# A change to a kernel

A Trainium2 kernel in raw Bass. Each change is traced through the code before it is run; then its result is given, and at the end why.

## The inputs

From the reference program:

~~~python
kernel_name = 'mk_perceiver_d1_seqx_r4_1a2707'
~~~

The reference program's inputs, by name, type and shape:

~~~text
x: float32 [4, 256, 256]
ctx_768: float32 [4, 4096, 192]
L0_xattn_wq: float32 [256, 256]
L0_xattn_bq: float32 [256]
L0_xattn_wk: float32 [256, 192]
L0_xattn_bk: float32 [256]
L0_xattn_wv: float32 [256, 192]
L0_xattn_bv: float32 [256]
L0_xattn_wo: float32 [256, 256]
L0_xattn_bo: float32 [256]
L0_attn_w_qkv: float32 [256, 768]
L0_attn_b_qkv: float32 [768]
L0_attn_w_out: float32 [256, 256]
L0_attn_b_out: float32 [256]
L0_ffn_Wr: float32 [256, 16]
L0_ffn_br: float32 [16]
L0_ffn_W1: float32 [16, 256, 1024]
L0_ffn_b1: float32 [16, 1024]
L0_ffn_W2: float32 [16, 1024, 256]
L0_ffn_b2: float32 [16, 256]
~~~

## The kernel

This version passes the check below. Parts that the changes do not touch are left out, as marked.

~~~python
from contextlib import ExitStack
import numpy as np
import concourse.bass as bass
from concourse import mybir
F32 = mybir.dt.float32
BF16 = mybir.dt.bfloat16
U32 = mybir.dt.uint32
I32 = mybir.dt.int32
ACT = mybir.ActivationFunctionType
# ... lines 10 to 15 stand in the diff
TOK = BATCH * SEQ
TT = TOK // P
KE = EMB // P
KC = CTX // 2
GH = 4
GROUPS = BATCH * HEADS // GH
NG = HEADS // GH
KT = KV // P
CH = 512
NCH = KV // CH
VW = HD + 1
SLOTS = 6
K_PART = (0, 0, 0, 1, 1, 2)
Q_PART = (0, 1, 2, 0, 1, 0)
STK = SLOTS * HD
# ... lines 31 to 36 stand in the diff
HC = HID // P
SLOT_TILES = NSEL * TOK // P + BANKS - 1
class Counter:
    def __init__(self, sem):
        self.sem, self.value = sem, 0
def build(nc, a, out, scratch):
    ctx = ExitStack()
    with ctx:
        def counter(name):
            return Counter(ctx.enter_context(nc.semaphore(name)))
        queue = {n: [] for n in ("pe", "act", "dve", "pool", "sp")}
        waited = {n: {} for n in queue}
        every = []
        def put(engine, make, sem, after=(), by=1):
            waits = []
            for c, v in after:
                if waited[engine].get(c, 0) < v:
                    waited[engine][c] = v
                    waits.append((c.sem, v))
            if sem is not None:
                sem.value += by
                if sem not in every:
                    every.append(sem)
            queue[engine].append((waits, make, sem.sem if sem else None, by))
            return (sem, sem.value) if sem else None
        def dma(engine, dst, src, sem, after=()):
# ... lines 63 to 76 stand in the diff
                v = v.rearrange("p (a b) -> p a b", a=shape[0])
            elif len(shape) == 3:
# ... lines 79 to 84 stand in the diff
        identf = carve((P,))
        identb = carve((P,), BF16)
        lsel = carve((P,))
        stats = carve((TT, 6))
        mv = carve((TT, 2))
# ... lines 90 to 96 stand in the diff
        dve_ln = counter("dve_ln")
        pe_lnT = counter("pe_lnT")
        act_lnT = counter("act_lnT")
        act_ln = counter("act_ln")
        dma("sp", x, a["x"], ld_const)
# ... lines 102 to 108 stand in the diff
            for i in range(TT):
                t2 = put("dve", lambda e, i=i: e.bn_aggr(mv[:, i, :], stats[:, i, :]), dve_ln, [t])
            var = rtmp[:, 0, :]
            t = put("dve", lambda e: e.tensor_scalar_add(var, mv[:, :, 1], EPS), dve_ln, [t2])
            t = put("act", lambda e: e.activation(rstd, var, ACT.Ln), act_ln, [t])
            t = put("act", lambda e: e.activation(rstd, rstd, ACT.Exp, scale=-0.5), act_ln, [t])
            sq = rtmp[:, 1, :]
            for _ in range(2):
                t = put("dve", lambda e: e.tensor_tensor(sq, rstd, rstd, ALU.mult), dve_ln, [t])
# ... lines 118 to 128 stand in the diff
                    dst = bank(banks[n % 2])
# ... lines 130 to 149 stand in the diff
        wv = carve((2, EMB))
        wo = carve((NG, EMB))
        bk = carve((KE,))
        bv = carve((NG,))
        bq = carve((KE,))
        part_max = carve((GH * 2, NCH))
        neg_max = carve((GH * 2,))
        neg_rest = carve((GH * 2,))
        neg_parts = carve((3, GH * 2), BF16)
        keep_top, top[0] = top[0], setup_at
        xn1 = carve((TT, EMB))
        xT1 = carve((KE, TOK))
        wq = carve((KE, EMB))
        qf = carve((KE, TOK))
# ... lines 164 to 171 stand in the diff
        for dst, src in ((wk, "wkT"), (wv, "wvT")):
            dma("sp", dst[0:KC], a[src], ld_w)
# ... lines 174 to 228 stand in the diff
        exp_done = []
        pv_done = []
        max_used = [None, None]
        n_max = [0]
        pieces_read = [[]]
        pieces_ready = {}
        val_written = {}
# ... lines 236 to 257 stand in the diff
                    t = dma("sp", kstack[g % 3][s * HD:(s + 1) * HD, h], pieces[row:row + HD, K_PART[s]],
                            ld_k[g % 3], after)
            k_ready[g] = t
# ... lines 261 to 267 stand in the diff
                                                      start=(k == 0), stop=(k == 1)),
                        pe_proj, opt(t_in, t_w, x_free[0]))
            ctx_used[i] = t
            sl = slice(c * CH, (c + 1) * CH)
            hi = pieces[:, 0, sl]
            t_hi = put("act", lambda e: e.activation(hi, dst, ACT.Identity, bias=bk[:, m:m + 1]), act_hi,
                       [t] + pieces_read[0])
            r = rest[c % 2]
# ... lines 276 to 282 stand in the diff
            pieces_ready[mt] = [t_hi, t]
        rest_used = [None, None]
# ... lines 285 to 291 stand in the diff
                t = put("pe", lambda e, k=k: e.matmul(dst, ctx_in[i][0:KC, k, j * P:(j + 1) * P], wv[0:KC, k],
                                                      start=(k == 0), stop=(k == 1)),
                        pe_proj, opt(t_in, t_w, x_free[0]))
            if j == CH // P - 1:
                ctx_used[i] = t
            old = pv_done[(b * NG - 1) * KT + t_] if b else None
            x_free[0] = val_written[b, t_] = put("act", lambda e: e.activation(
                vals[:, t_].rearrange("p (h w) -> p h w", w=VW)[:, :, 0:HD],
                dst.rearrange("p (h w) -> p h w", w=HD), ACT.Copy), act_val, opt(t, old, t_vones))
        def max_task(g, n):
            hq, c = divmod(n, NCH)
            h, qt = divmod(hq, 2)
            i = n_max[0] % 2
            n_max[0] += 1
# ... lines 306 to 312 stand in the diff
            t = put("dve", lambda e: e.tensor_reduce(neg_max, part_max, AX_X, ALU.max, negate=True), dve_neg,
                    [max_used[0], max_used[1]])
            t = put("dve", lambda e: e.tensor_copy(neg_parts[:, 0], neg_max), dve_neg, [t, (pe_end, pe_end.value)])
            t = put("dve", lambda e: e.tensor_tensor(neg_rest, neg_max, neg_parts[:, 0], ALU.subtract), dve_neg, [t])
            t = put("dve", lambda e: e.tensor_copy(neg_parts[:, 1], neg_rest), dve_neg, [t])
            t = put("dve", lambda e: e.tensor_tensor(neg_parts[:, 2], neg_rest, neg_parts[:, 1], ALU.subtract),
                    dve_neg, [t])
            both = bank(M_BANKS[0], 2)
            for hq in range(GH * 2):
                t2 = put("pe", lambda e, hq=hq: e.matmul(both[STK:ROWS, hq * P:(hq + 1) * P], neg_parts[:, :, hq],
                                                         identb, start=True, stop=True),
                         pe_end, [t, max_used[0], max_used[1], t_identb])
            t = put("dve", lambda e: e.tensor_copy(qstack[g % 3][STK:ROWS].rearrange("p h t -> p (h t)"),
                                                   both[STK:ROWS]), dve_neg, [t2])
            max_used[0] = max_used[1] = neg_ready[g] = t
# ... lines 328 to 341 stand in the diff
            w = opt(exp_done[n], val_written[b, t_], o_read[0], t_vones)
            for j in range(GH):
# ... lines 344 to 366 stand in the diff
            for hg in range(NG):
                t = put("pe", lambda e, hg=hg: e.matmul(xb, o_norm[:, hg, qt * P:(qt + 1) * P], w[:, hg],
                                                        start=(hg == 0), stop=(hg == NG - 1)),
                        pe_out, opt(norm_done[NG - 1], x_free[0]))
            i = b * (SEQ // P) + qt
            x_free[0] = put("dve", lambda e: e.tensor_tensor(x[:, i], xb, x[:, i], ALU.add), dve_end, [t])
        def finish_tasks(g):
            b, hg = divmod(g, NG)
            todo = {1: lambda: end_norm(hg, bv)}
            if hg == NG - 1:
                todo[3] = lambda: out_project(b, 0, wo)
                todo[4] = lambda: out_project(b, 1, wo)
            return todo
        MAXES = GH * 2 * NCH
        for s in range(-2, GROUPS + 1):
# ... lines 382 to 410 stand in the diff
        top[0] = kept
        xn2 = carve((TT, EMB))
        xT2 = carve((KE, TOK))
        wqkv = carve((KE, 3 * EMB))
        wo2 = carve((NG, EMB))
        bqkv = carve((2 * KE,))
        bv2 = carve((NG,))
        bo2 = carve((EMB,))
        wmask = carve((2, WIN))
        hmask = carve((P // HD,))
        q2 = carve((KE, TOK))
# ... lines 422 to 430 stand in the diff
        for dst, src in ((wqkv, "w_qkv"), (wo2, "w_out"), (bqkv, "b_qk"), (bv2, "b_v"), (bo2, "b_out"),
# ... lines 432 to 440 stand in the diff
                       [t_wb, (dve_ln, dve_ln.value)])
        free = [None, None]
        n = 0
        for m in range(2 * KE):
            for half in range(2):
                dst = bank(2 + n % 2)
                for k in range(KE):
                    t = put("pe", lambda e, m=m, half=half, k=k, dst=dst: e.matmul(
                        dst, wqkv[:, k, m * P:(m + 1) * P], xT2[:, k, half * CH:(half + 1) * CH],
                        start=(k == 0), stop=(k == KE - 1)), pe_qkv, opt(t_xT, t_wb, free[n % 2]))
                to = (q2 if m < KE else k2)[:, m % KE, half * CH:(half + 1) * CH]
                sc = QSCALE if m < KE else 1.0
                free[n % 2] = put("dve", lambda e, m=m, dst=dst, to=to, sc=sc: e.tensor_scalar(
                    to, dst, bqkv[:, m:m + 1], sc, ALU.add, ALU.mult), dve_qkv, [t])
                n += 1
            if m < KE:
                for j in range(P // HD):
                    t_qm = put("dve", lambda e, m=m, j=j: e.tensor_scalar_mul(
                        qm[:, m * (P // HD) + j], q2[:, m], hmask[:, j:j + 1]), dve_qkv, [free[0], free[1]])
        for i in range(TT):
            dst = bank(2 + n % 2)[:, 0:EMB]
            for k in range(KE):
                t = put("pe", lambda e, i=i, k=k, dst=dst: e.matmul(
                    dst, xT2[:, k, i * P:(i + 1) * P], wqkv[:, k, 2 * EMB:3 * EMB],
                    start=(k == 0), stop=(k == KE - 1)), pe_qkv, opt(t_xT, t_wb, free[n % 2]))
            free[n % 2] = put("dve", lambda e, i=i, dst=dst: e.tensor_copy(
                vals2[:, i].rearrange("p (h w) -> p h w", w=VW)[:, :, 0:HD],
# ... lines 468 to 483 stand in the diff
            for j in range(GH):
                h = hg * GH + j
                t = put("pe", lambda e, j=j, h=h: e.matmul(
# ... lines 487 to 542 stand in the diff
        xT3 = carve((KE, TOK))
        wr = carve((KE, BANKS))
        br = carve((BANKS,))
        b2 = carve((EMB,))
        bank_no = carve((BANKS,))
        tile_size = carve((TT,))
        tile_no = carve((SLOT_TILES,))
        before = carve((P,))
# ... lines 551 to 561 left out
        both = padded[:, TT:]
# ... lines 563 to 566 left out
        tiles = carve((BANKS,))
# ... lines 568 to 572 left out
        past = carve((SLOT_TILES, BANKS))
        ownerf = carve((SLOT_TILES,))
        owner = carve((SLOT_TILES,), I32)
        RING = 5
        w1s = [carve((KE, HID)) for _ in range(RING)]
        w2s = [carve((HC, EMB)) for _ in range(RING)]
        b1s = [carve((HC,)) for _ in range(RING)]
        xin = [carve((EMB,)) for _ in range(RING)]
        xTt = [carve((KE, P)) for _ in range(2)]
        hid = [carve((HC, P)) for _ in range(2)]
        yout = [carve((EMB,)) for _ in range(3)]
        picked = [carve((EMB,)) for _ in range(4)]
        ld_c = counter("ld_c")
# ... lines 586 to 592 stand in the diff
            return v.rearrange("p (o e) -> p o e", o=1).broadcast_to([P, TT, BANKS])
        def over_banks(v):
            return v.rearrange("p (t o) -> p t o", o=1).broadcast_to([P, TT, BANKS])
        for i in range(TT):
            for k in range(KE):
                t = put("pe", lambda e, i=i, k=k: e.matmul(bank(2)[:, i * BANKS:(i + 1) * BANKS],
                                                           xT3[:, k, i * P:(i + 1) * P], wr[:, k],
                                                           start=(k == 0), stop=(k == KE - 1)), pe_r, [t_xT, t_wc])
        lgp = bank(2)[:, 0:TT * BANKS].rearrange("p (t e) -> p t e", t=TT)
        t = put("dve", lambda e: e.tensor_tensor(logit, lgp, over_tiles(br), ALU.add), dve_r, [t])
        t = put("dve", lambda e: e.reduce_max(lmax, logit, AX_X), dve_r, [t])
        t = put("dve", lambda e: e.tensor_tensor(logit, logit, over_banks(lmax), ALU.subtract), dve_r, [t])
        t = put("act", lambda e: e.activation(prob, logit, ACT.Exp), act_r, [t])
        t = put("dve", lambda e: e.reduce_sum(psumr, prob, AX_X), dve_r, [t])
        t = put("dve", lambda e: e.reciprocal(prec, psumr), dve_r, [t])
# ... lines 608 to 666 left out
        pe_x, act_x, pe_h, act_h, dve_h, pe_y, dve_y = (counter(n) for n in (
# ... lines 668 to 671 left out
        def load_tile(j):
            i = j % RING
# ... lines 674 to 678 left out
                    ld_w12[i].sem, 16)
                return e.dma_start(b1s[i], a["b1"][bass.ds(owns, 1)].rearrange("o p k -> p (o k)"))
            ld_w12[i].value += 32
            w_in[j] = put("sp", weights, ld_w12[i], opt(t_owner, down_pe.get(j - RING)), 16)
        def load_rows(j):
            x_in[j] = dma("act", xin[j % RING], scratch["slots_x"][j * P:(j + 1) * P], ld_x[j % RING],
                          opt(t_rows, turned.get(j - RING)))
# ... lines 686 to 693 stand in the diff
                           opt(t, up_pe.get(j - 2)))
        def up(j):
            for hb in range(2):
                dst = bank(2 * (j % 2) + hb)
                for q in range(HC // 2):
                    hc = hb * (HC // 2) + q
                    for k in range(KE):
                        t = put("pe", lambda e, k=k, q=q, hc=hc, dst=dst: e.matmul(
                            dst[:, q * P:(q + 1) * P], w1s[j % RING][:, k, hc * P:(hc + 1) * P], xTt[j % 2][:, k],
                            start=(k == 0), stop=(k == KE - 1)), pe_h,
                            opt(w_in[j], xT_in[j], *h_in.get(j - 2, ())))
                ws = opt(t, down_pe.get(j - 2))
                for q in range(HC // 2):
# ... lines 707 to 711 left out
                    else:
                        t_a = put("act", lambda e, hc=hc, src=src: e.activation(
# ... lines 714 to 742 left out
        for i in range(TT):
            t = put("pe", lambda e, i=i: e.matmul(bank(i // 4)[0:BANKS, (i % 4) * P:(i % 4 + 1) * P], gate[:, i],
                                                  identf, start=True, stop=True), pe_r,
# ... lines 746 to 782 left out
        def _(e):
            play("pe", e)
        @block.scalar
        def _(e):
            play("act", e)
        @block.vector
        def _(e):
            play("dve", e)
        @block.gpsimd
        def _(e):
            play("pool", e)
        @block.sync
        def _(e):
            play("sp", e)
def layouts(i):
    f = np.float32
    def rows(w, k, p=P):
# ... lines 800 to 840 left out
        "tile_size": spread(P * np.arange(TT, dtype=f)),
# ... lines 842 to 845 left out
def kernel(**inputs):
# ... lines 847 to 854 left out
    scratch = {"qparts": nc.dram_tensor("qparts", (3, EMB, TOK), BF16, kind="Internal").ap()}
    for name in ("slots_x", "slots_y"):
        scratch[name] = nc.dram_tensor(name, (SLOT_TILES * P, EMB), F32, kind="Internal").ap()
# ... lines 858 to 860 left out
~~~

## The check

Each version is built for the chip and then run in the instruction-level simulator with its race detector on. The run must end, and the outputs must be finite and agree with the reference within bounds. A version can fail by a data race, a semaphore race, a deadlock, NaN or inf, wrong values, a read of memory that it has not written, or a refusal by the build. The simulator fills memory that was never written with NaN and refuses most reads of bytes that still belong to an earlier tile.

## Change 1, to the kernel above

~~~diff
--- before.py
+++ after.py
@@ -10,6 +10,7 @@
 ALU = mybir.AluOpType
 AX_X = mybir.AxisListType.X
 P = 128
+WORDS = 53000
 BATCH, SEQ, EMB = 4, 256, 256
 KV, CTX = 4096, 192
 HEADS, HD = 16, 16
@@ -31,6 +32,7 @@
 ROWS = STK + 3
 QSCALE = 1.0 / HD ** 0.5
 EPS = 1e-5
+NW = 3
 HALF = 32
 WIN = P + HALF
 BANKS, HID, NSEL = 16, 1024, 2
@@ -63,14 +65,14 @@
             return put(engine, lambda e, d=dst, s=src: e.dma_start(d, s), sem, after, 16)
         def phase_end():
             return [(c, c.value) for c in every]
-        arena = ctx.enter_context(nc.sbuf_tensor("arena", [P, 52600], F32))
+        arena = ctx.enter_context(nc.sbuf_tensor("arena", [P, WORDS], F32))
         top = [0]
         def carve(shape, dt=F32):
             n = int(np.prod(shape)) * (2 if dt == BF16 else 4)
             n = (n + 3) // 4
             v = arena[:, top[0]:top[0] + n]
             top[0] += n
-            assert top[0] <= 52600, top[0]
+            assert top[0] <= WORDS, top[0]
             if dt != F32:
                 v = v.bitcast(dt)
             if len(shape) == 2:
@@ -79,6 +81,9 @@
                 v = v.rearrange("p (a b c) -> p a b c", a=shape[0], b=shape[1])
             return v
         psum = ctx.enter_context(nc.psum_tensor("psum", [P, 8 * 512], F32))
+        S_BANKS = (0, 2)
+        M_BANKS = (4, 5)
+        X_BANK, O_BANK = 6, 7
         def bank(i, n=1):
             return psum[:, i * 512:(i + n) * 512]
         x = carve((TT, EMB))
@@ -90,7 +95,6 @@
         rstd = carve((TT,))
         rtmp = carve((2, TT))
         o_raw = carve((SEQ,))
-        o_rl = carve((SEQ,))
         o_norm = carve((NG, SEQ))
         kept = top[0]
         ld_const = counter("ld_const")
@@ -102,7 +106,7 @@
         for dst, src in ((identf, "identf"), (lsel, "lsel")):
             t_const = dma("sp", dst, a[src], ld_const)
         t_identb = put("dve", lambda e: e.tensor_copy(identb, identf), dve_ln, [t_const])
-        def layernorm_T(xT, xn, after, banks):
+        def layernorm(xn, after):
             for i in range(TT):
                 put("dve", lambda e, i=i: e.bn_stats(stats[:, i, :], x[:, i, :]), dve_ln, after)
             t = (dve_ln, dve_ln.value)
@@ -118,11 +122,11 @@
                 t = put("dve", lambda e: e.tensor_tensor(sq, sq, var, ALU.mult), dve_ln, [t])
                 t = put("dve", lambda e: e.tensor_scalar(sq, sq, -0.5, 1.5, ALU.mult, ALU.add), dve_ln, [t])
                 t = put("dve", lambda e: e.tensor_tensor(rstd, rstd, sq, ALU.mult), dve_ln, [t])
-            norm = []
-            for i in range(TT):
-                norm.append(put("dve", lambda e, i=i: e.tensor_scalar(
-                    xn[:, i, :], x[:, i, :], mv[:, i, 0:1], rstd[:, i:i + 1], ALU.subtract, ALU.mult), dve_ln, [t]))
-            done, n = [], 0
+            return [put("dve", lambda e, i=i: e.tensor_scalar(
+                xn[:, i, :], x[:, i, :], mv[:, i, 0:1], rstd[:, i:i + 1], ALU.subtract, ALU.mult), dve_ln, [t])
+                for i in range(TT)]
+        def turn_rows(xT, xn, norm, banks):
+            n = 0
             evac = [None] * 2
             for k in range(KE):
                 for half in range(TT // 4):
@@ -130,20 +134,18 @@
                     for j in range(4):
                         i = 4 * half + j
                         w = [norm[i], t_const] + ([evac[n % 2]] if evac[n % 2] else [])
-                        t = put("pe", lambda e, i=i, j=j, k=k, dst=dst: e.matmul(
-                            dst[:, j * P:(j + 1) * P], xn[:, i, k * P:(k + 1) * P], identf, start=True, stop=True),
-                            pe_lnT, w)
+                        t = put("pe", lambda e, i=i, j=j, k=k, dst=dst: e.transpose(
+                            dst[:, j * P:(j + 1) * P], xn[:, i, k * P:(k + 1) * P], identf), pe_lnT, w)
                     evac[n % 2] = put("act", lambda e, k=k, half=half, dst=dst: e.activation(
                         xT[:, k, half * CH:(half + 1) * CH], dst, ACT.Copy), act_lnT, [t])
-                    done.append(evac[n % 2])
                     n += 1
-            return done[-1]
+            return evac[1]
         kstack = [carve((GH, KV), BF16) for _ in range(3)]
-        setup_at = top[0]
+        setup_at = top[0] - 2 * GH * KV // 2
         pieces = carve((3, KV), BF16)
         vals = carve((KT, HEADS * VW))
         ctx_in = [carve((2, CH)) for _ in range(2)]
-        wts = [carve((GH * SEQ,)) for _ in range(2)]
+        wts = [carve((GH * SEQ,)) for _ in range(NW)]
         qstack = [carve((GH, SEQ), BF16) for _ in range(3)]
         rest = [carve((CH,)) for _ in range(2)]
         wk = carve((2, EMB))
@@ -164,8 +166,7 @@
         bo_bc = carve((EMB,))
         qparts = carve((3, KE, TOK), BF16)
         qrest = carve((CH,))
-        blank = carve((EMB,))
-        assert top[0] <= keep_top
+        assert top[0] <= setup_at + 2 * GH * KV // 2
         top[0] = keep_top
         ld_w = counter("ld_w")
         dma("sp", wq, a["wqT"], ld_w)
@@ -174,55 +175,54 @@
         for dst, src in ((wo, "woT"), (bk, "bk"), (bv, "bv"), (bq, "bq"), (bo_bc, "bo")):
             t_w = dma("sp", dst, a[src], ld_w)
         pool_set = counter("pool_set")
-        for s in range(3):
-            t_ones = put("pool", lambda e, s=s: e.memset(kstack[s][STK:ROWS], 1.0), pool_set)
+        t_ones = [put("pool", lambda e: e.memset(kstack[0][STK:ROWS], 1.0), pool_set)]
+        t_vones = put("pool", lambda e: e.memset(vals.rearrange("p t (h w) -> p t h w", w=VW)[:, :, :, HD], 1.0),
+                      pool_set, t_ones)
         dve_set = counter("dve_set")
-        t_zero = put("dve", lambda e: e.memset(psum[:, :], 0.0), dve_set)
-        t_blank0 = put("pool", lambda e: e.memset(blank, 0.0), pool_set, [t_ones])
-        st_blank = counter("st_blank")
-        for j in range(SLOT_TILES):
-            t_blank = dma("sp", scratch["slots_x"][j * P:(j + 1) * P], blank, st_blank, [t_blank0])
-        t_xT = layernorm_T(xT1, xn1, [t_const, t_zero], (0, 1))
-        pe_q, dve_q, act_q, st_q = counter("pe_q"), counter("dve_q"), counter("act_q"), counter("st_q")
-        free = [None, None]
-        for m in range(KE):
-            for half in range(2):
-                n = 2 * m + half
-                dst = bank(2 + n % 2)
-                for k in range(KE):
-                    t = put("pe", lambda e, m=m, half=half, k=k, dst=dst: e.matmul(
-                        dst, wq[:, k, m * P:(m + 1) * P], xT1[:, k, half * CH:(half + 1) * CH],
-                        start=(k == 0), stop=(k == KE - 1)), pe_q, [t_xT, t_w] + [f for f in [free[n % 2]] if f])
-                sl = slice(half * CH, (half + 1) * CH)
-                free[n % 2] = t = put("dve", lambda e, m=m, sl=sl, dst=dst: e.tensor_scalar(
-                    qf[:, m, sl], dst, bq[:, m:m + 1], QSCALE, ALU.add, ALU.mult), dve_q, [t])
-                t = put("dve", lambda e, m=m, sl=sl: e.tensor_copy(qparts[:, 0, m, sl], qf[:, m, sl]), dve_q, [t])
-                t = put("dve", lambda e, m=m, sl=sl: e.tensor_tensor(
-                    qrest, qf[:, m, sl], qparts[:, 0, m, sl], ALU.subtract), dve_q, [t])
-                t = put("dve", lambda e, m=m, sl=sl: e.tensor_copy(qparts[:, 1, m, sl], qrest), dve_q, [t])
-                t = put("dve", lambda e, m=m, sl=sl: e.tensor_tensor(
-                    qparts[:, 2, m, sl], qrest, qparts[:, 1, m, sl], ALU.subtract), dve_q, [t])
-        qd = scratch["qparts"].rearrange("s (k p) t -> s p k t", p=P)
-        for s in range(3):
-            t_qd = dma("sp", qd[s], qparts[:, s], st_q, [t])
-        for i in range(TT):
-            t_bo = put("dve", lambda e, i=i: e.tensor_tensor(x[:, i, :], x[:, i, :], bo_bc, ALU.add), dve_q,
-                       [t_w, (dve_ln, dve_ln.value)])
-        setup_done = phase_end()
-        t_vones = put("pool", lambda e: e.memset(vals.rearrange("p t (h w) -> p t h w", w=VW)[:, :, :, HD], 1.0),
-                      pool_set, setup_done)
-        S_BANKS = (0, 2)
-        M_BANKS = (4, 5)
-        X_BANK, O_BANK = 6, 7
+        t_zero = put("dve", lambda e: e.memset(bank(O_BANK), 0.0), dve_set)
+        pe_q, dve_q, st_q = counter("pe_q"), counter("dve_q"), counter("st_q")
+        setup = {}
+        def normalise():
+            setup["rows"] = layernorm(xn1, [t_const])
+            for i in range(TT):
+                put("dve", lambda e, i=i: e.tensor_tensor(x[:, i, :], x[:, i, :], bo_bc, ALU.add), dve_q,
+                    [t_w, (dve_ln, dve_ln.value)])
+        def project_q():
+            t_xT = turn_rows(xT1, xn1, setup["rows"], (0, 1))
+            free, sub = [None, None], None
+            for m in range(KE):
+                for half in range(2):
+                    n = 2 * m + half
+                    dst = bank(2 + n % 2)
+                    for k in range(KE):
+                        t = put("pe", lambda e, m=m, half=half, k=k, dst=dst: e.matmul(
+                            dst, wq[:, k, m * P:(m + 1) * P], xT1[:, k, half * CH:(half + 1) * CH],
+                            start=(k == 0), stop=(k == KE - 1)), pe_q, [t_xT, t_w] + ([free[n % 2]] if n > 1 else []))
+                    sl = slice(half * CH, (half + 1) * CH)
+                    free[n % 2] = t = put("dve", lambda e, m=m, sl=sl, dst=dst: e.tensor_scalar(
+                        qf[:, m, sl], dst, bq[:, m:m + 1], QSCALE, ALU.add, ALU.mult), dve_q, [t])
+                    t = put("dve", lambda e, m=m, sl=sl: e.tensor_copy(qparts[:, 0, m, sl], qf[:, m, sl]), dve_q, [t])
+                    t = put("dve", lambda e, m=m, sl=sl: e.tensor_tensor(
+                        qrest, qf[:, m, sl], qparts[:, 0, m, sl], ALU.subtract), dve_q, [t] + ([sub] if sub else []))
+                    t = put("dve", lambda e, m=m, sl=sl: e.tensor_copy(qparts[:, 1, m, sl], qrest), dve_q, [t])
+                    sub = t = put("dve", lambda e, m=m, sl=sl: e.tensor_tensor(
+                        qparts[:, 2, m, sl], qrest, qparts[:, 1, m, sl], ALU.subtract), dve_q, [t])
+            qd = scratch["qparts"].rearrange("s (k p) t -> s p k t", p=P)
+            for s in range(3):
+                setup["q"] = dma("act", qd[s], qparts[:, s], st_q, [t])
+            setup["done"] = [setup["q"], (dve_q, dve_q.value), (pe_q, pe_q.value)]
+            for s in (1, 2):
+                t_ones.append(put("pool", lambda e, s=s: e.memset(kstack[s][STK:ROWS], 1.0), pool_set,
+                                  setup["done"] + [t_ones[-1], t_vones, (pool_part, pool_part.value)]))
         pe_proj, pe_score, pe_max, pe_pv, pe_end = (counter(n) for n in ("pe_proj", "pe_score", "pe_max", "pe_pv", "pe_end"))
         act_hi, act_exp, act_val = counter("act_hi"), counter("act_exp"), counter("act_val")
         dve_rest, dve_max, dve_end, dve_neg = (counter(n) for n in ("dve_rest", "dve_max", "dve_end", "dve_neg"))
         pool_part = counter("pool_part")
-        ld_ctx = [counter(f"ld_ctx{i}") for i in range(2)]
+        ld_ctx = [counter(f"ld_ctx{i}") for i in range(len(ctx_in))]
         ld_k = [counter(f"ld_k{i}") for i in range(3)]
         ld_q = [counter(f"ld_q{i}") for i in range(3)]
         x_free = [None]
-        ctx_used = [None, None]
+        ctx_used = [None] * len(ctx_in)
         n_ctx = [0]
         ctx_now = [None]
         scores_done = {}
@@ -236,22 +236,36 @@
         k_ready, q_ready, neg_ready = {}, {}, {}
         def opt(*t):
             return [v for v in t if v]
-        def load_ctx(b, c):
-            i = n_ctx[0] % 2
+        chunks = []
+        for s in range(-2, GROUPS):
+            if s % 2 == 0 and s + 2 < GROUPS:
+                chunks += [((s + 2) // NG, c) for c in range(NCH)]
+            if s % NG == NG - 1 and (s + 1) // NG < BATCH:
+                chunks += [((s + 1) // NG, c) for c in range(NCH)]
+        loaded = []
+        def load_ctx():
+            n = len(loaded)
+            if n < len(chunks):
+                b, c = chunks[n]
+                i = n % len(ctx_in)
+                loaded.append(dma("sp", ctx_in[i][0:KC], a["ctxT"][b, :, :, c * CH:(c + 1) * CH], ld_ctx[i],
+                                  opt(ctx_used[i])))
+        def next_ctx():
+            n = n_ctx[0]
             n_ctx[0] += 1
-            t = dma("sp", ctx_in[i][0:KC], a["ctxT"][b, :, :, c * CH:(c + 1) * CH], ld_ctx[i],
-                    opt(ctx_used[i]) + setup_done)
-            return i, t
+            load_ctx()
+            return n % len(ctx_in), loaded[n]
+        load_ctx()
         def load_q(g):
             b, hg = divmod(g, NG)
-            after = opt(scores_done.get(g - 3)) + setup_done + [t_qd]
+            after = opt(scores_done.get(g - 3)) + [setup["q"]]
             for s in range(SLOTS):
                 src = scratch["qparts"][Q_PART[s], hg * GH * HD:(hg + 1) * GH * HD, b * SEQ:(b + 1) * SEQ]
                 t = dma("sp", qstack[g % 3][s * HD:(s + 1) * HD], src.rearrange("(h d) t -> d h t", d=HD),
                         ld_q[g % 3], after)
             q_ready[g] = t
         def scatter_k(g):
-            after = opt(scores_done.get(g - 3), *pieces_ready[g // 2])
+            after = opt(scores_done.get(g - 3), *pieces_ready[g // 2]) + (setup["done"] if g else [])
             for h in range(GH):
                 row = ((g % 2) * GH + h) * HD
                 for s in range(SLOTS):
@@ -261,7 +275,7 @@
             pieces_read[0] = opt(*pieces_read[0]) + [t]
         def project_k(mt, c):
             b, m = divmod(mt, 2)
-            i, t_in = load_ctx(b, c)
+            i, t_in = next_ctx()
             dst = bank(X_BANK)
             for k in range(2):
                 t = put("pe", lambda e, k=k: e.matmul(dst, wk[0:KC, k, m * P:(m + 1) * P], ctx_in[i][0:KC, k],
@@ -276,7 +290,8 @@
             t_r = put("dve", lambda e: e.scalar_tensor_tensor(r, dst, bk[:, m:m + 1], hi, ALU.add, ALU.subtract),
                       dve_rest, opt(t_hi, rest_used[c % 2]))
             x_free[0] = t_r
-            t = put("pool", lambda e: e.tensor_copy(pieces[:, 1, sl], r), pool_part, [t_r] + pieces_read[0])
+            t = put("pool", lambda e: e.tensor_copy(pieces[:, 1, sl], r), pool_part,
+                    [t_r, (pool_set, pool_set.value)] + pieces_read[0])
             t = put("pool", lambda e: e.tensor_tensor(pieces[:, 2, sl], r, pieces[:, 1, sl], ALU.subtract),
                     pool_part, [t])
             rest_used[c % 2] = t
@@ -285,7 +300,7 @@
         def project_v(b, t_):
             c, j = divmod(t_, CH // P)
             if j == 0:
-                ctx_now[0] = load_ctx(b, c)
+                ctx_now[0] = next_ctx()
             i, t_in = ctx_now[0]
             dst = bank(X_BANK)[:, 0:EMB]
             for k in range(2):
@@ -306,7 +321,7 @@
             dst = bank(M_BANKS[i])
             t = put("pe", lambda e: e.matmul(dst, qstack[g % 3][0:STK, h, qt * P:(qt + 1) * P],
                                              kstack[g % 3][0:STK, h, c * CH:(c + 1) * CH], start=True, stop=True),
-                    pe_max, opt(k_ready[g], q_ready[g], max_used[i]) + setup_done)
+                    pe_max, opt(k_ready[g], q_ready[g], max_used[i]))
             max_used[i] = put("dve", lambda e: e.reduce_max(part_max[:, hq, c:c + 1], dst, AX_X), dve_max,
                               opt(t, (dve_neg, dve_neg.value)))
         def max_end(g):
@@ -328,14 +343,14 @@
         def scores(g, t_):
             n = g * KT + t_
             dst = bank(S_BANKS[n % 2], 2)
-            w = opt(k_ready[g], neg_ready[g], exp_done[n - 2] if n >= 2 else None, t_ones) + setup_done
+            w = opt(k_ready[g], neg_ready[g], exp_done[n - 2] if n >= 2 else None, t_ones[g % 3])
             for h in range(GH):
                 t = put("pe", lambda e, h=h: e.matmul(dst[:, h * SEQ:(h + 1) * SEQ],
                                                       kstack[g % 3][0:ROWS, h, t_ * P:(t_ + 1) * P],
                                                       qstack[g % 3][0:ROWS, h], start=True, stop=True), pe_score, w)
             scores_done[g] = t
-            exp_done.append(put("act", lambda e: e.activation(wts[n % 2], dst, ACT.Exp), act_exp,
-                                opt(t, pv_done[n - 2] if n >= 2 else None) + setup_done))
+            exp_done.append(put("act", lambda e: e.activation(wts[n % NW], dst, ACT.Exp), act_exp,
+                                opt(t, pv_done[n - NW] if n >= NW else None)))
         def weigh(g, t_):
             n = g * KT + t_
             b, hg = divmod(g, NG)
@@ -344,23 +359,23 @@
                 h = hg * GH + j
                 t = put("pe", lambda e, j=j, h=h: e.matmul(
                     bank(O_BANK)[32 * j:32 * j + VW, 0:SEQ], vals[:, t_, h * VW:(h + 1) * VW],
-                    wts[n % 2][:, j * SEQ:(j + 1) * SEQ], start=(t_ == 0), stop=(t_ == KT - 1)), pe_pv, w)
+                    wts[n % NW][:, j * SEQ:(j + 1) * SEQ], start=(t_ == 0), stop=(t_ == KT - 1)), pe_pv, w)
             pv_done.append(t)
         o_read = [t_zero]
         norm_done = {}
         def end_copy(last):
-            o_read[0] = put("dve", lambda e: e.tensor_copy(o_raw, bank(O_BANK)[:, 0:SEQ]), dve_end,
-                            opt(last, (pe_end, pe_end.value)))
+            o_read[0] = put("act", lambda e: e.activation(o_raw, bank(O_BANK)[:, 0:SEQ], ACT.Copy), act_end,
+                            opt(last, (pe_end, pe_end.value), (dve_end, dve_end.value)))
         def end_norm(hg, bias):
             xb = bank(X_BANK)[:, 0:SEQ]
             t = put("pe", lambda e: e.matmul(xb, lsel, o_raw, start=True, stop=True), pe_end,
                     opt(o_read[0], x_free[0]))
-            x_free[0] = t = put("dve", lambda e: e.reciprocal(o_rl, xb), dve_end, [t])
-            t = put("dve", lambda e: e.tensor_tensor(o_norm[:, hg], o_raw, o_rl, ALU.mult), dve_end,
-                    opt(t, (pe_out, pe_out.value)))
+            x_free[0] = t = put("dve", lambda e: e.reciprocal(o_norm[:, hg], xb), dve_end,
+                                [t, (pe_out, pe_out.value)])
+            t = put("dve", lambda e: e.tensor_tensor(o_norm[:, hg], o_raw, o_norm[:, hg], ALU.mult), dve_end, [t])
             norm_done[hg] = put("dve", lambda e: e.tensor_scalar_add(o_norm[:, hg], o_norm[:, hg], bias[:, hg:hg + 1]),
                                 dve_end, [t])
-        pe_out = counter("pe_out")
+        pe_out, act_end = counter("pe_out"), counter("act_end")
         x_done = []
         def out_project(b, qt, w):
             xb = bank(X_BANK)[:, 0:EMB]
@@ -382,29 +397,38 @@
             nxt = s + 1
             if s % 2 != 0 and s + 2 < GROUPS:
                 scatter_k(s + 2)
-            if s + 2 < GROUPS:
+            if 0 <= s and s + 2 < GROUPS:
                 load_q(s + 2)
+            if s == -2:
+                normalise()
             todo = finish_tasks(s - 1) if s >= 1 else {}
             given = 0
-            for t_ in range(KT + 1):
+            for t_ in range(KT + 2):
                 if 0 <= s < GROUPS and t_ < KT:
                     scores(s, t_)
-                if 0 <= nxt < GROUPS:
-                    while given < min(MAXES, (t_ + 1) * MAXES // (KT - 4)):
+                def maxes(upto):
+                    nonlocal given
+                    while 0 <= nxt < GROUPS and given < min(MAXES, upto):
                         max_task(nxt, given)
                         given += 1
-                    if t_ == KT - 3:
-                        max_end(nxt)
-                if t_ > 0 and 0 <= s < GROUPS:
-                    weigh(s, t_ - 1)
+                maxes((2 * t_ + 1) * MAXES // (2 * KT - 2))
+                if t_ == KT and 0 <= nxt < GROUPS:
+                    max_end(nxt)
+                if t_ > 1 and 0 <= s < GROUPS:
+                    weigh(s, t_ - 2)
+                maxes((2 * t_ + 2) * MAXES // (2 * KT - 2))
                 if t_ in todo:
                     todo[t_]()
                 if s % 2 == 0 and (s + 2) // 2 < GROUPS // 2 and t_ % 2 == 1 and t_ < 2 * NCH:
                     project_k((s + 2) // 2, t_ // 2)
                     if t_ // 2 == NCH - 1:
                         scatter_k(s + 2)
-                if s % NG == NG - 1 and (s + 1) // NG < BATCH and t_ > 0:
-                    project_v((s + 1) // NG, t_ - 1)
+                if s % NG == NG - 1 and (s + 1) // NG < BATCH and t_ > 1:
+                    project_v((s + 1) // NG, t_ - 2)
+            if s == -2:
+                project_q()
+                load_q(0)
+                load_q(1)
             if 0 <= s < GROUPS:
                 end_copy(pv_done[-1])
         fresh = phase_end()
@@ -422,9 +446,9 @@
         qm = carve((HEADS, TOK))
         k2 = carve((KE, TOK))
         vals2 = carve((TT, HEADS * VW))
-        biased = [carve((GH, WIN)) for _ in range(2)]
-        nmax = [carve((GH,)) for _ in range(2)]
-        wt2 = [carve((GH, WIN)) for _ in range(2)]
+        biased = [carve((GH, WIN)) for _ in range(3)]
+        nmax = [carve((GH,)) for _ in range(3)]
+        wt2 = [carve((GH, WIN)) for _ in range(3)]
         wTa = [carve((GH * P,)) for _ in range(2)]
         wTb = [carve((GH * P,)) for _ in range(2)]
         ld_b = counter("ld_b")
@@ -432,9 +456,14 @@
                          (wmask, "wmask"), (hmask, "hmask")):
             t_wb = dma("sp", dst, a[src], ld_b, fresh)
         pool_b = counter("pool_b")
+        blank = carve((EMB,))
+        t = put("pool", lambda e: e.memset(blank, 0.0), pool_b, fresh)
+        st_blank = counter("st_blank")
+        for j in range(SLOT_TILES):
+            t_blank = dma("sp", scratch["slots_x"][j * P:(j + 1) * P], blank, st_blank, [t])
         t_vones = put("pool", lambda e: e.memset(vals2.rearrange("p t (h w) -> p t h w", w=VW)[:, :, :, HD], 1.0),
-                      pool_b, fresh)
-        t_xT = layernorm_T(xT2, xn2, fresh, (0, 1))
+                      pool_b, fresh + [t])
+        t_xT = turn_rows(xT2, xn2, layernorm(xn2, fresh), (0, 1))
         pe_qkv, dve_qkv = counter("pe_qkv"), counter("dve_qkv")
         for i in range(TT):
             t_bo = put("dve", lambda e, i=i: e.tensor_tensor(x[:, i], x[:, i], bo2, ALU.add), dve_qkv,
@@ -468,16 +497,16 @@
                 dst.rearrange("p (h w) -> p h w", w=HD)), dve_qkv, [t, t_vones])
             n += 1
         qkv_done = [free[0], free[1], t_qm, t_vones]
-        pe_s2, dve_s2, act_s2, pe_t2, act_t2, dve_t2, pe_v2 = (counter(n) for n in (
-            "pe_s2", "dve_s2", "act_s2", "pe_t2", "act_t2", "dve_t2", "pe_v2"))
+        pe_s2, dve_s2, act_s2, pe_t2, act_t2, pe_v2 = (counter(n) for n in (
+            "pe_s2", "dve_s2", "act_s2", "pe_t2", "act_t2", "pe_v2"))
         s_read = [None, None]
         t_read = [None, None]
-        w_read = [None, None]
+        w_read = [None] * 3
         wT_read = [None, None]
         soft = {}
         def softmax2(u):
             b, hg, qt = u // 8, (u // 2) % 4, u % 2
-            i = u % 2
+            i, r = u % 2, u % 3
             at = b * SEQ + qt * (SEQ - WIN)
             tok = b * SEQ + qt * P
             dst = bank(2 * i, 2).rearrange("p (h w) -> p h w", h=GH)[:, :, 0:WIN]
@@ -487,56 +516,67 @@
                     dst[:, j], qm[:, h, tok:tok + P], k2[:, h // (P // HD), at:at + WIN], start=True, stop=True),
                     pe_s2, opt(s_read[i]) + qkv_done)
             s_read[i] = t = put("dve", lambda e: e.tensor_tensor(
-                biased[i], dst, wmask[:, qt:qt + 1].broadcast_to([P, GH, WIN]), ALU.add), dve_s2, opt(t, w_read[i]))
-            t = put("dve", lambda e: e.tensor_reduce(nmax[i], biased[i], AX_X, ALU.max, negate=True), dve_s2, [t])
+                biased[r], dst, wmask[:, qt:qt + 1].broadcast_to([P, GH, WIN]), ALU.add), dve_s2, opt(t, w_read[r]))
+            t = put("dve", lambda e: e.tensor_reduce(nmax[r], biased[r], AX_X, ALU.max, negate=True), dve_s2, [t])
             for j in range(GH):
-                t2 = put("act", lambda e, j=j: e.activation(wt2[i][:, j], biased[i][:, j], ACT.Exp,
-                                                            bias=nmax[i][:, j:j + 1]), act_s2, opt(t, w_read[i]))
+                t2 = put("act", lambda e, j=j: e.activation(wt2[r][:, j], biased[r][:, j], ACT.Exp,
+                                                            bias=nmax[r][:, j:j + 1]), act_s2, opt(t, w_read[r]))
             soft[u] = t2
+        def halves(u):
+            b, qt = u // 8, u % 2
+            full_at, edge_at, lo = ((0, P, 0), (HALF, 0, P - HALF))[qt]
+            return full_at, edge_at, lo, 2 * b + qt, 2 * b + 1 - qt
+        wT_done = {}
+        def turn2(u):
+            i, r = u % 2, u % 3
+            full_at, edge_at, lo, _, _ = halves(u)
+            for j in range(GH):
+                ta = put("pe", lambda e, j=j: e.transpose(bank(4)[:, j * P:(j + 1) * P],
+                                                          wt2[r][:, j, full_at:full_at + P], identf),
+                         pe_t2, opt(soft[u], t_read[0]))
+            for j in range(GH):
+                tb = put("pe", lambda e, j=j: e.matmul(bank(5)[lo:lo + HALF, j * P:(j + 1) * P],
+                                                       wt2[r][:, j, edge_at:edge_at + HALF],
+                                                       identf, start=True, stop=True), pe_t2, opt(t_read[1]))
+            w_read[r] = tb
+            t_read[0] = put("act", lambda e: e.activation(wTa[i], bank(4), ACT.Copy), act_t2, opt(ta, wT_read[i]))
+            t_read[1] = put("act", lambda e: e.activation(wTb[i][lo:lo + HALF], bank(5)[lo:lo + HALF], ACT.Copy),
+                            act_t2, opt(tb, wT_read[i]))
+            wT_done[u] = (t_read[0], t_read[1])
         def weigh2(u):
             b, hg, qt = u // 8, (u // 2) % 4, u % 2
             i = u % 2
-            full, edge = ((0, P), (P, 0)) if qt == 0 else ((HALF, P), (0, P - HALF))
-            ft, et = 2 * b + qt, 2 * b + 1 - qt
-            lo = edge[1]
-            for j in range(GH):
-                put("pe", lambda e, j=j: e.matmul(bank(4)[:, j * P:(j + 1) * P], wt2[i][:, j, full[0]:full[0] + P],
-                                                  identf, start=True, stop=True), pe_t2, opt(soft[u], t_read[0]))
-            t_a = (pe_t2, pe_t2.value)
-            for j in range(GH):
-                t = put("pe", lambda e, j=j: e.matmul(bank(5)[lo:lo + HALF, j * P:(j + 1) * P],
-                                                      wt2[i][:, j, edge[0]:edge[0] + HALF],
-                                                      identf, start=True, stop=True), pe_t2, opt(t_read[1]))
-            w_read[i] = t
-            t_read[0] = ta = put("act", lambda e: e.activation(wTa[i], bank(4), ACT.Copy), act_t2,
-                                 opt(t_a, wT_read[i]))
-            t_read[1] = tb = put("dve", lambda e: e.tensor_copy(wTb[i][lo:lo + HALF], bank(5)[lo:lo + HALF]),
-                                 dve_t2, opt(t, wT_read[i]))
+            _, _, lo, ft, et = halves(u)
             o = bank(O_BANK)
             for j in range(GH):
                 h = hg * GH + j
                 put("pe", lambda e, j=j, h=h: e.matmul(
                     o[32 * j:32 * j + VW, qt * P:(qt + 1) * P], vals2[:, ft, h * VW:(h + 1) * VW],
-                    wTa[i][:, j * P:(j + 1) * P], start=True, stop=False), pe_v2, opt(ta, o_read[0]) + qkv_done)
+                    wTa[i][:, j * P:(j + 1) * P], start=True, stop=False), pe_v2,
+                    opt(wT_done[u][0], o_read[0]) + qkv_done)
             for j in range(GH):
                 h = hg * GH + j
                 t = put("pe", lambda e, j=j, h=h: e.matmul(
                     o[32 * j:32 * j + VW, qt * P:(qt + 1) * P], vals2[lo:lo + HALF, et, h * VW:(h + 1) * VW],
                     wTb[i][lo:lo + HALF, j * P:(j + 1) * P], start=False, stop=True,
-                    tile_position=(lo, 32 * j)), pe_v2, [tb])
+                    tile_position=(lo, 32 * j)), pe_v2, [wT_done[u][1]])
             wT_read[i] = t
             if qt == 1:
                 end_copy(t)
+        def finish2(u):
+            b, hg, qt = u // 8, (u // 2) % 4, u % 2
+            if qt == 1:
                 end_norm(hg, bv2)
-                if hg == NG - 1:
-                    out_project(b, 0, wo2)
-                    out_project(b, 1, wo2)
+        def project2(u):
+            b, hg, qt = u // 8, (u // 2) % 4, u % 2
+            if qt == 1 and hg == NG - 1:
+                out_project(b, 0, wo2)
+                out_project(b, 1, wo2)
         UNITS = BATCH * NG * 2
-        for u in range(UNITS + 1):
-            if u < UNITS:
-                softmax2(u)
-            if u:
-                weigh2(u - 1)
+        for u in range(UNITS + 5):
+            for lag, step in enumerate((softmax2, None, turn2, weigh2, finish2, project2)):
+                if step and 0 <= u - lag < UNITS:
+                    step(u - lag)
         fresh = phase_end()
         top[0] = kept
         xn3 = carve((TT, EMB))
@@ -586,7 +626,7 @@
         for dst, src in ((wr, "Wr"), (br, "br"), (b2[0:BANKS], "b2"), (bank_no, "bank_no"),
                          (tile_size, "tile_size"), (tile_no, "tile_no"), (before, "before"), (ones, "ones")):
             t_wc = dma("sp", dst, a[src], ld_c, fresh)
-        layernorm_T(xT3, xn3, fresh, (0, 1))
+        turn_rows(xT3, xn3, layernorm(xn3, fresh), (0, 1))
         t_xT = (act_lnT, act_lnT.value)
         pe_r, dve_r, act_r = counter("pe_r"), counter("dve_r"), counter("act_r")
         def over_tiles(v):
@@ -686,8 +726,8 @@
         def turn(j):
             dst = bank(6 + j % 2)[:, 0:KE * P]
             for k in range(KE):
-                t = put("pe", lambda e, k=k: e.matmul(dst[:, k * P:(k + 1) * P], xin[j % RING][:, k * P:(k + 1) * P],
-                                                      identf, start=True, stop=True), pe_x,
+                t = put("pe", lambda e, k=k: e.transpose(dst[:, k * P:(k + 1) * P],
+                                                         xin[j % RING][:, k * P:(k + 1) * P], identf), pe_x,
                         opt(x_in[j], xT_in.get(j - 2)))
             turned[j] = t
             xT_in[j] = put("dve", lambda e: e.tensor_copy(xTt[j % 2].rearrange("p k t -> p (k t)"), dst), act_x,
~~~

### Trace

1. Hunks in order.
- `WORDS = 53000`, `NW = 3`; the arena grows; bank constants move up; `o_rl` goes.
- `layernorm_T` splits into `layernorm` and `turn_rows`, which uses `transpose` into fp32 PSUM.
- `setup_at` moves back over `kstack[1]` and `kstack[2]`; `wts` gets 3 buffers; `blank` moves to phase 2.
- Pool memsets are reordered; `t_zero` covers only `O_BANK`; setup becomes `normalise` and `project_q`; `setup_done` goes.
- `load_ctx` prefetches from `chunks`; `load_q`, `scatter_k`, `project_k`, `max_task`, `scores` change waits.
- `end_copy` moves to ScalarE (`act_end`); `end_norm` works in `o_norm`.
- Main loop: `KT + 2` trips, `weigh` lags 2.
- Phase 2: three-deep `biased/nmax/wt2`, staged pipeline; `turn` transposes.

2. Space, in words. Persistent: 2048+128+64+128+48+16+8+16+256+1024 = 3736. `kstack` 3×8192 = 24576, `pieces` 6144, `vals` 32×272 = 8704, `ctx_in` 2048, `wts` 3072, `qstack` 1536, `rest` 1024, `wk/wv` 1024, `wo` 1024, small buffers 2+4+2+64+8+8+12 = 100. Total 52988 ≤ 53000. The arena is 212000 bytes; the Trainium skill, SBUF — State Buffer, gives 224 KiB active less 16 KiB scratch, about 208 KiB. It fits by about 800 bytes. The setup area is 2048×3+512+256+3072+512 = 10496 ≤ 16384. Phase 2 sums to about 32000.

3. Setup aliasing. `xn1` to `qrest` cover `kstack[1]` and 2304 words of `kstack[2]`. `scatter_k(0)` writes only `kstack[0]`; `scatter_k(g>0)` and the two late memsets wait on `setup["done"]`. That holds `st_q` = 48, `dve_q` at its final value (8 adds plus 20), and `pe_q` = 8. The last `pe_q` waited on `t_xT` = `evac[1]`, the fourth evacuation, which followed every transpose of `xn1`. The adds that read `bo_bc` count on `dve_q`. Closed.

4. `t_vones` and `pieces`. `vals` no longer overlaps setup, so the early memset is free. `(pool_set, value)` in `project_k` is 2 at s=-2 and 4 at s=0; both are queued earlier on Pool. The late memsets wait on `pool_part` = 16, all earlier on Pool, and on `st_q`, which needs no later Pool work.

5. Prefetch and `ctx_used`. `next_ctx` for chunk n issues load n+1 into buffer (n+1)%2 after `ctx_used` of that buffer, set by chunk n-1. For n=0, load 1 waits on nothing; n=1 issues load 2 after chunk 0's matmul. For value chunks, `ctx_used[i]` is set at j=3 before the next `next_ctx`. The order of `chunks` matches: even s projects K, s = -1, 3, 7, 11 projects V. On `ld_ctx[0]`, load 2 waits for a matmul that waited for 16, so one DMA is in flight per semaphore. The batch used, `(s+2)//NG`, equals `divmod(mt, 2)[0]`.

6. SP queue cycle? After s=-2: load 8, `scatter_k(0)`, `load_q(0)`, `load_q(1)`, `scatter_k(1)`, then load 9. The `qd` stores sit on ScalarE behind `dve_q`, which depends on PE and ScalarE work queued earlier. `project_v(0, 0)` needs load 9 only at j=0 of chunk 9, after waits that setup satisfies. No cycle.

7. Banks with `setup_done` removed. `max_task` uses banks 4, 5, untouched by setup. `scores(0, 0)` writes banks 0-1 after `neg_ready[0]`; that chains through `q_ready[0]`, `st_q`, `dve_q`, `pe_q` to the last `act_lnT` read. Banks 2-3 are likewise read by `dve_q` before `st_q`. `project_q` guards reuse with `free[n % 2]` for n=2, 3.

8. Shrunk `t_zero`. `end_copy` reads all 128 partitions of bank 7 columns 0:256, of which matmuls write 17 per quadrant; the memset covers the rest, and the first `weigh` waits on `o_read[0]` = `t_zero`. Every other read matches a write: `both[96:99]`, `bank(5)[lo:lo+HALF]`, full `bank(4)`, `lsel` output over 128 partitions. The phase 3 reads in lines 608-782 are left out; banks 0-6 are all written in phase 1, banks 4 and 5 in full by `max_task`.

9. `wts` ring. `scores(n)` needs `pv_done[n-3]`; at trip t_, `weigh(t_-3)` was recorded at trip t_-1. At t_=3, s=0, `pv_done[0]` exists. At t_=0 of the next group all 32 exist. `weigh(31)` runs at t_=33. Indices hold.

10. Max count. `MAXES` = 64, divisor 62. At t_=30 the second call gives 62×64//62 = 64, so all are issued before `max_end` at t_=32. The copy into `qstack[g%3][96:99]` follows `scores(g-3)` through the PE matmul it waits on; `load_q(g)` writes rows 0:96 only.

11. `project_v(b, t_-2)` follows `weigh(s, t_-2)` in the same trip; `old` index (4b-1)×32+t exists. ScalarE waits there on a PE instruction already queued. Closed.

12. `end_copy` on ScalarE. It waits on the last weigh, on `pe_end` (the `lsel` matmul reading `o_raw`) and on `dve_end` (the multiply reading `o_raw`), recorded at t_=1 of the same s. The next `weigh` at t_=2 waits on `o_read[0]`. In `end_norm`, the reciprocal overwrites `o_norm[:, hg]` after `pe_out`, the earlier `out_project` readers. The multiply reads `o_raw` after the reciprocal, which follows the matmul, which follows the copy. For the last group, s=16 runs `finish_tasks(15)`.

13. Phase 2 pipeline, iteration U: `softmax2(U)`, `turn2(U-2)`, `weigh2(U-3)`, `finish2(U-4)`, `project2(U-5)`.
- `softmax2(U)` takes `w_read[U%3]` from `turn2(U-3)`, issued in iteration U-1. That `tb` follows, on PE, the transposes that waited on `soft[U-3]`, so the Exp reads of `biased` and `nmax` are covered. The Trainium skill, TensorE: Matmul & The Clock Gate, states matmuls complete in program order.
- The edge matmuls loading `wt2` wait only on `t_read[1]`; the sequencer has already passed the `soft[u]` wait queued before them.
- `turn2(u)` overwrites `wTa[i]` after `wT_read[i]` from `weigh2(u-2)`, issued in iteration u+1, before iteration u+2. Correct.
- `t_read[0]`, `t_read[1]` order banks 4 and 5 against the previous ScalarE copies.

14. `o_raw` in phase 2. `end_copy` for u=1 is in iteration 4, `end_norm` in iteration 5, the next `end_copy` (u=3) in iteration 6 with `pe_end` and `dve_end` current. In iteration 5 `weigh2(2)` precedes `finish2(1)` and leaves `o_read[0]` unchanged, so `end_norm` waits on the right copy. For u=7: `end_norm(3)` in iteration 11, `project2` in 12, `end_norm(0)` of the next batch (u=9) in 13 with `pe_out` current. The loop ends at U=36, reaching `project2(31)`.

15. `blank`. The memset waits on `fresh`, the stores wait on the memset, and `st_blank` enters the next `phase_end`. `t_vones` waits on the first `pool_b` count. `blank` is reused only after that phase end.

16. Transposes: fp32 in, fp32 PSUM out, `identf` fp32, 128×128, each evacuated in full. The Trainium skill, PSUM — Partial Sum Buffer, says transposes write the input dtype uncast, so the types agree.

17. Weighing. No fault follows from the printed lines. The riskiest new access is `scatter_k(1)` and the late memsets overwriting the aliased setup area, closed by `setup["done"]`. The arena margin of about 800 bytes is the next risk. The version is expected to pass.

Verdict before the run: it passes the check (chance of passing: 72 in 100).

### Result

The version failed with a data race.

~~~text
PsumBankConflict: PSUM bank conflict (core 0): PE WRITE(psum) and the earlier PE WRITE(psum) both use PSUM bank 7, partitions 0-31, and nothing orders them: the earlier instruction is PE instruction #5789 and engine PE is only synchronized with PE instructions through #5784. PSUM collision: two Tensor Engine matmuls from different row tiles (stationary operands at SBUF partitions 0 and 96, tiling mode 32x32) write the same PSUM bank quadrant (partitions 0-16 and 0-16) without ordering. The PE array runs different row tiles of one tiling mode concurrently; on trn2 this is NRT error 1004 (PSUM_COLLISION) at 4 or more fp32 columns per matmul and silently wrong sums at 1-2 columns.
Prior Instruction I-7825 :  PE Matmult out=[dt.float32@psum_set+3584:[[4096, 17], [1, 128]]] in=[dt.float32@arena_set+38516:[[53000, 32], [1, 128]], dt.float32@arena_set+31736:[[53000, 32], [1, 17]]] start_tensor_calc=False stop_tensor_calc=True tile_size=(32, 32) tile_position=(0, 0)  update:S[pe_v2]++1
Current Instruction I-7849 :  PE Matmult out=[dt.float32@psum_set+3712:[[4096, 17], [1, 128]]] in=[dt.float32@arena_set+5127028:[[53000, 32], [1, 128]], dt.float32@arena_set+5119464:[[53000, 32], [1, 17]]] start_tensor_calc=False stop_tensor_calc=True tile_size=(32, 32) tile_position=(96, 0)  update:S[pe_v2]++1
~~~

## Trying a fix

Two PE writes to bank 7, partitions 0-16, are unordered. The prior one, column 3584 and row tile 0, is the first edge matmul of `weigh2(0)`; the current one, column 3712 and row tile 96, is that of `weigh2(1)`. Iteration 3 now queues `turn2(1)`, then `weigh2(0)`: if #5789 opens the edge matmuls, the four full ones are #5785-5788 and `turn2(1)` ends at #5784, exactly the synchronized point. `weigh2(1)`, in iteration 4, waits only on `wT_done[1]`. Formerly `turn2`'s work stood inside `weigh2`, after the previous unit's edges, so its copies ordered them. A repair needs a wait on unit u-1's last edge: `wT_read[1 - i]`. Even units already have it through `o_read[0]`. Put on the full matmuls, it precedes both kinds. The other printed matmuls start their operands at partition 0.

~~~diff
--- before.py
+++ after.py
@@ -554,5 +554,5 @@
                     o[32 * j:32 * j + VW, qt * P:(qt + 1) * P], vals2[:, ft, h * VW:(h + 1) * VW],
                     wTa[i][:, j * P:(j + 1) * P], start=True, stop=False), pe_v2,
-                    opt(wT_done[u][0], o_read[0]) + qkv_done)
+                    opt(wT_done[u][0], o_read[0], wT_read[1 - i]) + qkv_done)
             for j in range(GH):
                 h = hg * GH + j
~~~

`wT_read[1 - i]` is the `pe_v2` count of the previous unit's last edge matmul, so every earlier write to bank 7 is complete before unit u writes. At u=0 it is `None` and `opt` drops it. The wait looks back to an instruction already queued on PE, so it adds no cycle, and no space is taken. Inside a unit, full and edge matmuls keep the order that passed before. The remaining risk is a hidden fault later in phase 2 or in phase 3. Chance of passing: 88 in 100.

The patched version passed the check.

The run confirms that the order was missing and that `wT_read[1 - i]` supplies it; the patched version was not run on a chip. The patch cures the fault. "A repair needs a wait on unit u-1's last edge" is too narrow: two units' edge matmuls in one row tile would do too. The wait would also serve beside `wT_done[u][1]`: in the failing run the full matmuls of `weigh2(1)`, queued before its edges, were not reported. Where the patch puts it, it also holds an odd unit's full matmuls.

## Why change 1 failed

The Trainium skill, PSUM — Partial Sum Buffer, gives the rule: two row tiles of one tiling mode may not write one bank quadrant at the same time, and software has to order them; queue order is not enough. Before the change, each unit's own copies carried that order.

A real overlap of matmuls this wide (128 fp32 columns; the message says 4 or more) raises error 1004 on a chip. Here 19 other matmuls lie between the pair, and whether they keep it apart on a chip is open.

The trace in hindsight. Step 13 walked the new pipeline but checked only `biased`, `nmax`, `wt2`, `wTa` and banks 4 and 5. No step set the bank 7 writes of consecutive `weigh2` calls against each other, though `tile_position=(lo, 32 * j)` with its alternating `lo` is printed. Step 14 noted that `weigh2(2)` "leaves `o_read[0]` unchanged" and asked only whether `end_norm` gets the right copy. Step 13's "matmuls complete in program order" is true, but ordered completion does not exclude overlap.

Step 2 is also off: phase 2 sums to 39796 words, not "about 32000". The message's offset 38516 for `wTb[0]` agrees with the recount, and it still fits. Step 6 slips on a name: `project_v(0, 0)` reads load 8, and load 9 is first read by `project_v(0, 4)`; its finding of no cycle does not rest on that. Step 17's "No fault follows" is false.

To carry over. When a change moves a stage of a software pipeline or drops a wait, list the matmuls of different row tiles in one tiling mode that write one PSUM bank quadrant. For each pair, follow the waits that PE passes between the two, the later matmul's own included, back to a matmul or transpose queued on PE at or after the earlier matmul, or find an explicit PE drain between the two.
